# A change to a kernel

A Trainium2 kernel in raw Bass. Each change is traced through the code before it is run; then its result is given, and at the end why.

## The inputs

The reference program's inputs, by name, type and shape:

~~~text
x: float32 [32, 64, 256]
ctx_768: float32 [32, 1601, 192]
mask_BxS2_bk0: bool [32, 1601]
mask_BxS2_bf1: bool [32, 1601]
L0_xattn_ln_x_g: float32 [192]
L0_xattn_ln_x_b: float32 [192]
L0_xattn_ln_l_g: float32 [256]
L0_xattn_ln_l_b: float32 [256]
L0_xattn_qn_g: float32 [64]
L0_xattn_kn_g: float32 [64]
L0_xattn_Wq: float32 [256, 256]
L0_xattn_Wkv: float32 [512, 192]
L0_xattn_Wlkv: float32 [512, 256]
L0_xattn_Wo: float32 [256, 256]
L0_xattn_bo: float32 [256]
L0_attn_Wq: float32 [256, 256]
L0_attn_bq: float32 [256]
L0_attn_Wk: float32 [256, 256]
L0_attn_bk: float32 [256]
L0_attn_Wv: float32 [256, 256]
L0_attn_bv: float32 [256]
L0_attn_Wg: float32 [256, 256]
L0_attn_bg: float32 [256]
L0_attn_Wo: float32 [256, 256]
L0_attn_bo: float32 [256]
L0_ffn_w1: float32 [1024, 256]
L0_ffn_conv_w: float32 [1024, 1, 3]
L0_ffn_conv_b: float32 [1024]
L0_ffn_w2: float32 [256, 1024]
L1_xattn_Wq: float32 [256, 256]
L1_xattn_Wk: float32 [192, 256]
L1_xattn_Wv: float32 [192, 256]
L1_xattn_Wo: float32 [256, 256]
L1_attn_Wqk: float32 [256, 128]
L1_attn_bqk: float32 [128]
L1_attn_gamma: float32 [2, 128]
L1_attn_beta: float32 [2, 128]
L1_attn_Wv: float32 [256, 256]
L1_attn_bv: float32 [256]
L1_attn_rel_emb: float32 [32, 1]
L1_ffn_wg: float32 [256, 8]
L1_ffn_W1: float32 [8, 256, 1024]
L1_ffn_b1: float32 [8, 1024]
L1_ffn_W2: float32 [8, 1024, 256]
L1_ffn_b2: float32 [8, 256]
~~~

## The kernel

This version passes the check below. Parts that the changes do not touch are left out, as marked.

~~~python
import numpy as np
import concourse.bass as bass
from concourse import mybir
from contextlib import ExitStack
from itertools import zip_longest
F32 = mybir.dt.float32
F32R = mybir.dt.float32r
BF16 = mybir.dt.bfloat16
U8 = mybir.dt.uint8
U32 = mybir.dt.uint32
I32 = mybir.dt.int32
ALU = mybir.AluOpType
# ... lines 13 to 20 left out
def nth(batch, per_batch, k):
    return batch * per_batch + (k + 1)
class Chain:
    def __init__(self, engine, sem):
        self.engine, self.sem, self.before, self.base, self.k = engine, sem, 0, 0, 0
# ... lines 26 to 36 left out
def wait_apart(engine):
    engine.nop(nofuse=True)
# ... lines 39 to 43 left out
class Memory:
# ... lines 45 to 47 left out
    def sbuf(self, name, shape, dtype=F32):
        return self.ctx.enter_context(self.nc.sbuf_tensor(f"{self.stage}_{name}", shape, dtype))
    def psum(self, name, shape, dtype=F32):
        return self.ctx.enter_context(self.nc.psum_tensor(f"{self.stage}_{name}", shape, dtype))
    def sem(self, name):
        if name not in self.sems:
            self.sems[name] = self.nc.alloc_semaphore(f"{self.stage}_{name}")
        return self.sems[name]
# ... lines 56 to 62 left out
class Stream:
    def __init__(self, m, number):
        self.m, self.number = m, number
    def sbuf(self, name, shape, dtype=F32):
        return self.m.sbuf(f"{name}{self.number}", shape, dtype)
    def psum(self, name, shape, dtype=F32):
        return self.m.psum(f"{name}{self.number}", shape, dtype)
    def sem(self, name):
        return self.m.sem(f"{name}{self.number}")
# ... lines 72 to 110 left out
def by_token(nc, out, xT, w, halves=2):
# ... lines 112 to 115 left out
def by_dim(nc, out, xT, w, halves=2):
# ... lines 117 to 124 left out
def latent_projections(nc, consts, x, ln_g, ln_b, qn_g, kn_g, WqT, WlkvT, qT, klT, vl):
    N, D = x.shape
    GT = GROUP * TOK
    with ExitStack() as ctx:
        m = Memory(nc, ctx, "lp")
        sem = m.sem
# ... lines 131 to 191 left out
        def _(act):
            load_exp_and_ln(nc)
            act.wait_ge(sem("const_in"), 112)
            def work(b, r):
# ... lines 196 to 212 left out
                nc.scalar.activation(b.rn[:], b.rn[:], ACT.Exp, scale=-0.5).then_inc(b.sem("rn"), 1)
                yield
                act.wait_ge(b.sem("qT_ps"), r + 1)
                nc.scalar.activation(b.qkT[:, 0], b.pT[:], ACT.Copy).then_inc(b.sem("qT"), 1)
# ... lines 217 to 282 left out
KEYS = 124
CHUNKS = [(0, 4), (4, 3), (7, 3), (10, 3)]
NKT = 13
def latent_cross_attention(nc, consts, ctx_x, ctxT, mask, g, b, WkvT, qT, klT, vl, oT):
    NB, S2, DC = ctx_x.shape
    H = DC // 2
    PAD = NKT * KEYS
    LAST = S2 - (NKT - 1) * KEYS
    L = qT.shape[1] // NB
# ... lines 292 to 294 left out
    with ExitStack() as ctx:
        m = Memory(nc, ctx, "xa")
        sem = m.sem
# ... lines 298 to 338 left out
        augk = m.sbuf("augk", [96, 2, PAD + L], BF16)
        augq = m.sbuf("augq", [96, 256], BF16)
        maxes = m.sbuf("maxes", [128, 2, 2, 5])
        most = m.sbuf("most", [128, 2])
        neghi = m.sbuf("neghi", [128, 2], BF16)
        negmax = m.sbuf("negmax", [128, 2, 65])
        junk = m.sbuf("junk", [128, 2, 4 * KEYS], BF16)
        P = m.sbuf("P", [128, 2, 512])
# ... lines 347 to 351 left out
        ring = [m.psum(f"ring{k}", [128, 512]) for k in range(4)]
        sc = [m.psum(f"sc{k}", [128, 512]) for k in range(2)]
# ... lines 354 to 368 left out
        for kind, c in ROUNDS:
# ... lines 370 to 385 left out
        PLACE = {f[0]: n for n, f in enumerate(FILLS) if f}
# ... lines 387 to 416 left out
        def upto(engine, name, value):
            if not (isinstance(value, int) and value <= 0):
                engine.wait_ge(sem(name), value)
# ... lines 420 to 424 left out
        def _(sp):
# ... lines 426 to 476 left out
            def step(kind, c, n, s):
# ... lines 478 to 481 left out
                if kind == "PV" and c in (1, 3, 4, 6):
                    if there(n + 3):
                        sp.wait_ge(sem("pv"), nth(n, 7, c))
# ... lines 485 to 497 left out
        def _(pool):
# ... lines 499 to 501 left out
            nc.gpsimd.memset(bwide[:], 0.0).then_inc(sem("set"), 1)
# ... lines 503 to 508 left out
            nc.gpsimd.memset(negmax[:], 0.0).then_inc(sem("set"), 1)
            pool.wait_ge(sem("set"), 2)
            nc.gpsimd.memset(augk[0:1, :, :], 1.0)
            nc.gpsimd.memset(negmax[:, :, 64:65], 1.0).then_inc(sem("set"), 1)
            pool.wait_ge(sem("set"), 3)
            nc.gpsimd.memset(augk[32:33, :, :], 1.0).then_inc(sem("set"), 1)
            pool.wait_ge(sem("set"), 4)
            def step(kind, c, n, s):
                p, t = s % 2, s % DEEP
                if kind == "Q":
                    pool.wait_ge(sem("small_in"), 80 * (n + 1))
                    if not early(n, 2):
                        pool.wait_ge(sem("pv"), (n - 1) * 7)
# ... lines 522 to 527 left out
                    nc.gpsimd.tensor_scalar(augk[64:65, p, 0:PAD], mask8[64:65, t, :], -1.0, -MASKED, ALU.add, ALU.mult).then_inc(sem("augk"), 1)
                    pool.wait_ge(sem("augk"), nth(n, 1, 0))
# ... lines 530 to 546 left out
        def _(act):
            load_exp_and_ln(nc)
            act.wait_ge(sem("set"), 2)
            nc.scalar.activation(sig[:].rearrange("p t n -> p (t n)"), zero[:], ACT.Copy)
            nc.scalar.activation(wls[64:96, :], zero[64:96, 0:256], ACT.Copy).then_inc(sem("cleared"), 1)
# ... lines 552 to 554 left out
            nc.scalar.activation(bh[64:67, :], wk[64:67, 2, :], ACT.Copy).then_inc(sem("wh"), 1)
            act.wait_ge(sem("set"), 4)
            def step(kind, c, n, s):
# ... lines 558 to 560 left out
                if kind == "YA":
# ... lines 562 to 567 left out
                    nc.scalar.activation(raw[0:KEYS, t, t0:t0 + nt, DC], lnv[0:KEYS, t0:t0 + nt], ACT.Exp, scale=0.5).then_inc(sem("sigma"), 1)
                    act.wait_ge(sem("sigma"), nth(n, 4, c))
                    nc.scalar.activation(sig[0:KEYS, t0:t0 + nt, 64:67:2],
                                         raw[0:KEYS, t, t0:t0 + nt, DC].unsqueeze(2).to_broadcast([KEYS, nt, 2]), ACT.Copy).then_inc(sem("sighi"), 1)
                if kind == "SE":
# ... lines 573 to 576 left out
                    nc.scalar.activation(xhs[64:96, k0:k0 + W], ring[f % 4][64:96, 0:W], ACT.Copy).then_inc(sem("srow"), 1)
                if kind == "X":
# ... lines 579 to 581 left out
                    nc.scalar.activation(xh[:, k0:k0 + W], xTr[:, 0, k0:k0 + W], ACT.Copy).then_inc(sem("xhi"), 1)
# ... lines 583 to 596 left out
                if kind == "R":
# ... lines 598 to 601 left out
                    nc.scalar.activation(r, r, ACT.Exp, scale=-0.5).then_inc(sem("krn0"), 1)
                if kind == "KT":
                    for h in range(2):
                        f = PLACE["KT", c, h]
                        act.wait_ge(sem("kT_ps"), nth(n, 8, 2 * c + h))
                        if h == 0 and c == 0 and not early(n, 2):
                            act.wait_ge(sem("pv"), (n - 1) * 7)
                        nc.scalar.activation(kT[:, p, h, k0:k0 + W], ring[f % 4][:, 0:W], ACT.Copy).then_inc(sem("kT_out"), 1)
                if kind == "M":
# ... lines 611 to 613 left out
                    nc.scalar.activation(augq[0:65, :], ring[f % 4][0:65, 0:256], ACT.Copy).then_inc(sem("augq"), 1)
                if kind == "B":
                    act.wait_ge(sem("s_ps"), nth(n, 7, c))
# ... lines 617 to 625 left out
                    i.then_inc(sem("exped"), 1)
# ... lines 627 to 633 left out
                if kind == "F2":
# ... lines 635 to 638 left out
                    nc.scalar.activation(o_sb[:, p], ring[f % 4][:, 0:256].rearrange("p (o q) -> p o q", o=2), ACT.Copy).then_inc(sem("o_sb"), 1)
            schedule(step, act)
        @block.tensor
        def _(pe):
# ... lines 643 to 665 left out
            def step(kind, c, n, s):
# ... lines 667 to 669 left out
                if kind == "ST":
                    pe.wait_ge(sem("siglo"), nth(n, 4, c))
                    bank = room((kind, c, 0), n)
# ... lines 673 to 675 left out
                if kind == "K":
# ... lines 677 to 679 left out
                    for h2 in range(2):
                        bank = room((kind, c, h2), n)
                        for t in range(2 * h2, min(nt, 2 * h2 + 2)):
                            keys = slice(k0 + t * KEYS, k0 + (t + 1) * KEYS)
# ... lines 684 to 690 left out
                if kind == "KT":
                    pe.wait_ge(sem("khat"), nth(n, 4, c))
                    for o in range(2):
                        bank = room((kind, c, o), n)
# ... lines 695 to 698 left out
                if kind == "A":
                    pe.wait_ge(sem("kTr"), nth(n, 4, c))
                    pe.wait_ge(sem("q_r"), nth(n, 1, 0))
                    for o in range(2):
                        bank = room((kind, c, o), n)
                        nc.tensor.matmul(bank[:, 0:W], qblkr[:, p, o, :], kTr[:, c % 2, o, 0:W], start=True, stop=True).then_inc(sem("a_ps"), 1)
                if kind == "AL":
                    bank = room((kind, c, 0), n)
# ... lines 707 to 709 left out
                if kind == "M":
                    pe.wait_ge(sem("negmax"), nth(n, 1, 0))
                    bank = room((kind, c, 0), n)
# ... lines 713 to 715 left out
                if kind == "B":
                    s_ = sc[(c + p) % 2]
                    if c == 0:
                        pe.wait_ge(sem("augq"), nth(n, 1, 0))
                        pe.wait_ge(sem("augk"), nth(n, 1, 0))
# ... lines 721 to 730 left out
                    i.then_inc(sem("s_ps"), 1)
                if kind == "PV":
                    pe.wait_ge(sem("exped"), nth(n, 7, c))
# ... lines 734 to 745 left out
                    i.then_inc(sem("pv"), 1)
                if kind == "F1":
                    pe.wait_ge(sem("accn"), nth(n, 1, 0))
                    bank = room((kind, c, 0), n)
# ... lines 750 to 754 left out
                if kind == "F2":
                    pe.wait_ge(sem("accT"), nth(n, 1, 0))
                    bank = room((kind, c, 0), n)
# ... lines 758 to 765 left out
        def _(dve):
# ... lines 767 to 769 left out
            dve.wait_ge(sem("set"), 1)
# ... lines 771 to 777 left out
            v.tensor_copy(wf[H:H + 1, 1, :], sc[0][H:H + 1, :]).then_inc(sem("wf"), 1)
# ... lines 779 to 786 left out
            def step(kind, c, n, s):
# ... lines 788 to 801 left out
                if kind == "YB":
                    dve.wait_ge(sem("sighi"), nth(n, 4, c))
                    if not early(n, DEEP):
                        dve.wait_ge(sem("exped"), (n - 2) * 7)
                    v.tensor_scalar(nlr[0:KEYS, t3, t0:t0 + nt], lnv[0:KEYS, t0:t0 + nt], -0.5, None, ALU.mult)
                    v.tensor_tensor(sig[0:KEYS, t0:t0 + nt, 65], raw[0:KEYS, t3, t0:t0 + nt, DC], sig[0:KEYS, t0:t0 + nt, 64].bitcast(F32),
                                    ALU.subtract).then_inc(sem("siglo"), 1)
                if kind == "X":
# ... lines 810 to 813 left out
                    v.tensor_tensor(xhl[64:128, cols], xTr[0:64, 1, cols], xhl[0:64, cols].bitcast(F32), ALU.subtract).then_inc(sem("xlo"), 1)
# ... lines 815 to 828 left out
                if kind == "A":
                    if c == 0:
                        dve.wait_ge(sem("mbias"), nth(n, 1, 0))
                    for o in range(2):
# ... lines 833 to 836 left out
                        v.tensor_tensor_reduce(out=junk[:, o, 0:W], in0=ring[f % 4][:, 0:W], in1=mbias[:, p, k0:k0 + W],
                                               scale=1.0, scalar=-3.0e38, op0=ALU.add, op1=ALU.max,
                                               accum_out=maxes[:, p, o, c:c + 1]).then_inc(sem("maxed"), 1)
                if kind == "AL":
                    f = PLACE["AL", 0, 0]
                    dve.wait_ge(sem("a_ps"), nth(n, 9, 8))
                    v.tensor_reduce(maxes[:, p, :, 4], ring[f % 4][:, 0:128].rearrange("p (o k) -> p o k", o=2),
                                    AX.X, ALU.max).then_inc(sem("maxed"), 1)
                if kind == "mred":
                    dve.wait_ge(sem("maxed"), nth(n, 9, 8))
# ... lines 847 to 850 left out
                    v.scalar_tensor_tensor(out=negmax[:, :, 32], in0=most[:], scalar=-1.0, in1=neghi[:], op0=ALU.mult, op1=ALU.subtract).then_inc(sem("negmax"), 1)
                if kind == "F0":
                    dve.wait_ge(sem("pv"), nth(n, 7, 6))
# ... lines 854 to 877 left out
def gated_attention_and_ffn(nc, consts, x, oT, W, x2, q3T):
    N, D = x.shape
    GT = GROUP * TOK
    S = 64
# ... lines 882 to 885 left out
    with ExitStack() as ctx:
        m = Memory(nc, ctx, "gf")
        sem = m.sem
# ... lines 889 to 891 left out
        rows = m.sbuf("rows", [128, TOK])
# ... lines 893 to 1012 left out
        def _(pool):
            nc.gpsimd.memset(rows[:], 0.0).then_inc(sem("zero"), 1)
            nc.gpsimd.memset(mhalf[:], -0.5)
            nc.gpsimd.memset(ones[:], 1.0)
            nc.gpsimd.memset(padded[:], 0.0).then_inc(sem("set"), 1)
            pool.wait_ge(sem("zero"), 1)
            wait_apart(pool)
            nc.gpsimd.memset(rows[0:1], 1.0).then_inc(sem("row0"), 1)
            pool.wait_ge(sem("row0"), 1)
            wait_apart(pool)
            nc.gpsimd.memset(rows[32:33], 1.0).then_inc(sem("row0"), 1)
            pool.wait_ge(sem("row0"), 2)
            pool.wait_ge(sem("first_in"), FIRST)
            pool.wait_ge(sem("set"), 1)
# ... lines 1027 to 1041 left out
        def _(act):
            act.wait_ge(sem("first_in"), FIRST)
            nc.scalar.activation(identb[:], ident[:], ACT.Copy).then_inc(sem("identb"), 1)
            nc.scalar.activation(bhl[:], braw[:], ACT.Copy).then_inc(sem("bhi"), 1)
            act.wait_ge(sem("row0"), 2)
            nc.scalar.activation(rowsr[:], rows[:], ACT.Copy).then_inc(sem("rowsr"), 1)
            def attention(g):
                yield 7.5
                act.wait_ge(sem("lT_ps"), 2 * g + 1)
                nc.scalar.activation(lT[:], dim(pB), ACT.Copy).then_inc(sem("lT"), 1)
# ... lines 1052 to 1065 left out
                nc.scalar.activation(vb[:], tok(pA), ACT.Copy).then_inc(sem("vb"), 1)
# ... lines 1067 to 1071 left out
                nc.scalar.activation(lT[:], dim(pB), ACT.Copy, scale=0.5).then_inc(sem("lT"), 1)
            def ffn(g):
                if g == 0:
# ... lines 1075 to 1077 left out
                    nc.scalar.activation(h2r[:], w2[:], ACT.Abs, accum_out=wsum[:, 1:2]).then_inc(sem("wsum"), 1)
                yield 1
                act.wait_ge(sem("s_ps"), 2 * g + 1)
                if g:
                    act.wait_ge(sem("hs"), g * NF)
                nc.scalar.activation(srow[:], pH[:, 0:GT], ACT.Copy).then_inc(sem("srow"), 1)
                yield 1.8
                act.wait_ge(sem("xqT_ps"), g + 1)
                nc.scalar.activation(xqT[:], pE[:, 0:GT].bitcast(BF16).rearrange("p (k n) -> p k n", k=2), ACT.Copy).then_inc(sem("xqT"), 1)
# ... lines 1087 to 1100 left out
                act.wait_ge(sem("s_ps"), 2 * g + 2)
                nc.scalar.activation(srow2[:], pF[:, 0:GT], ACT.Copy).then_inc(sem("srow2"), 1)
                yield 35
                act.wait_ge(sem("l2_ps"), g + 1)
                nc.scalar.activation(lT2[:], dim(pG), ACT.Copy).then_inc(sem("lT2"), 1)
# ... lines 1106 to 1109 left out
                nc.scalar.activation(q3[:, g % 2], dim(pG), ACT.Copy, scale=0.25).then_inc(sem("q3"), 1)
            groups(attention, ffn)
        @block.tensor
        def _(pe):
# ... lines 1114 to 1162 left out
            def ffn(g):
                if g == 0:
                    yield -28
                    pe.wait_ge(sem("set"), 1)
# ... lines 1167 to 1173 left out
                i.then_inc(sem("s_ps"), 1)
# ... lines 1175 to 1202 left out
                i.then_inc(sem("s_ps"), 1)
# ... lines 1204 to 1221 left out
        def _(dve):
# ... lines 1223 to 1225 left out
            dve.wait_ge(sem("set"), 1)
            dve.wait_ge(sem("bhi"), 1)
            chain.step(v.tensor_tensor(blo[32:64], braw[32:64], bhl[32:64].bitcast(F32), ALU.subtract))
# ... lines 1229 to 1238 left out
            def normed(b, tag, X, Y, r):
                dve.wait_ge(sem(tag + "_rstd"), r)
                newton_rsqrt(chain, v, b.rstd[:], b.var[:], b.tmp[:])
                for t in range(GROUP):
                    i = v.tensor_scalar(Y[:, t, :], X[:, t, :], b.moments[:, t, 0:1], b.rstd[:, t:t + 1], ALU.subtract, ALU.mult)
                i.then_inc(sem(tag + "_norm"), 1)
            def attention(g):
# ... lines 1246 to 1287 left out
                if g >= 2:
                    dve.wait_ge(sem("s_ps"), 2 * (g - 1))
# ... lines 1290 to 1296 left out
                v.tensor_scalar(xq[:, g % 2], ln[:], ROUND, None, ALU.subtract).then_inc(sem("xq"), 1)
            def ffn(g):
                X = x1[:, g % 2]
                if g == 0:
# ... lines 1301 to 1306 left out
                    for k, (w, wq) in enumerate(((w1, w1q), (w2, w2q))):
                        yield -20 + 8 * k
                        chain.step(v.tensor_scalar(scr, w[:].rearrange("p a b -> p (a b)"), wscale[:, k:k + 1], ROUND, ALU.mult, ALU.add))
                        chain.step(v.tensor_scalar(scr, scr, ROUND, 1.0, ALU.subtract, ALU.min))
# ... lines 1311 to 1343 left out
                for f in range(0, NF, 2):
# ... lines 1345 to 1352 left out
                    v.tensor_scalar(h2q[:, f:f + 2], h2r[:, f:f + 2], ROUND, ROUND, ALU.add, ALU.subtract).then_inc(sem("h2q"), 1)
# ... lines 1354 to 1365 left out
def wide_cross_attention(nc, consts, ctxT, mask, Wkv, qT, oT):
    NB, DC, S2 = ctxT.shape
    H = DC // 2
    W2 = S2 + S2 % 2
    LAST = S2 - (NKT - 1) * KEYS
    L = qT.shape[1] // NB
# ... lines 1372 to 1377 stand in the diff
        sem = m.sem
        ident = m.sbuf("ident", [128, 128])
        raw = m.sbuf("raw", [128, 2, W2])
# ... lines 1381 to 1384 left out
        khi = m.sbuf("khi", [128, 2, 2, W2], F32R)
        klo = m.sbuf("klo", [128, 2, 2, W2], F32R)
        val = m.sbuf("val", [128, 2, NKT, NH, VW])
        qf = m.sbuf("qf", [128, 2, 4 * L])
        qhi = m.sbuf("qhi", [128, 2, 2, 4 * L], F32R)
        qlo = m.sbuf("qlo", [128, 2, 2, 4 * L], F32R)
        mask8 = m.sbuf("mask8", [128, W2], U8)
        some = m.sbuf("some", [128, 2])
        count = m.sbuf("count", [128, 1])
# ... lines 1394 to 1404 stand in the diff
        accs = m.sbuf("accs", [128, 256])
# ... lines 1406 to 1412 stand in the diff
                  ("A", 5), ("B", 4), ("A", 6), ("B", 5), ("A", 7), ("X", 3), ("V1", 0), ("V0", 1), ("PV", 3), ("PV", 4),
                  ("A", 8), ("B", 6), ("A", 9), ("B", 7), ("A", 10), ("Sn", 0), ("K", 3), ("V1", 1), ("Qn", 0), ("PV", 5), ("PV", 6),
                  ("A", 11), ("B", 8), ("A", 12), ("B", 9), ("Xn", 0), ("Sn", 1), ("V0", 2), ("V1", 2), ("PV", 7), ("PV", 8),
                  ("A", 13), ("B", 10), ("A", 14), ("B", 11), ("A", 15), ("Sn", 2), ("V0", 3), ("V1", 3), ("mred", 0), ("PV", 9), ("PV", 10),
                  ("B", 12), ("Q1n", 0), ("Xn", 1), ("Kn", 0), ("M", 0), ("PV", 11), ("PV", 12), ("F0", 0)]
        OF_B = ("B", "PV", "F0")
# ... lines 1419 to 1421 left out
        for kind, c in ROUNDS[turn:] + ROUNDS[:turn]:
# ... lines 1423 to 1428 left out
            elif kind == "A":
                FILLS += [((kind, c, o), "maxed", 32, 2 * c + o, 0) for o in range(2)]
            elif kind == "M":
                FILLS += [((kind, c, 0), "augq", 1, 0, -1)]
            elif kind == "F1":
                FILLS += [((kind, c, 0), "lden", 1, 0, -2)]
        while len(FILLS) % len(ring):
            FILLS.append(None)
        PLACE = {f[0]: n for n, f in enumerate(FILLS) if f}
# ... lines 1438 to 1471 left out
        def pbuf(c, p):
            return PBUF[NKT * p + c]
        def back(c, p):
            t = NKT * p + c
            return next(d for d in range(1, 2 * NKT) if PBUF[t - d] == PBUF[t])
        def first(n, *more):
            return isinstance(n, int) and n == 0 and all(more)
# ... lines 1479 to 1487 stand in the diff
            sp.dma_start(ident[:], consts["ident"]).then_inc(sem("const_in"), 16)
            sp.dma_start(sel[:], consts["sel"]).then_inc(sem("const_in"), 16)
            for rows, k, dims in ((slice(0, 128), 0, slice(0, 128)), (slice(0, 64), 1, slice(128, 192)),
                                  (slice(64, 128), 1, slice(0, 64)), (slice(0, 128), 2, slice(64, 192))):
                sp.dma_start(w_raw[rows, k, :], Wkv[dims, :]).then_inc(sem("const_in"), 16)
            sp.wait_ge(sem("zeroed"), 1)
            def load_ctx(c, n):
                k0, w = columns(c)
                w = min(w, S2 - k0)
                for k, (d0, d1) in enumerate(((0, 128), (128, DC))):
# ... lines 1498 to 1509 left out
            def step(kind, c, n, p):
# ... lines 1511 to 1515 left out
                if kind == "L":
                    sp.wait_ge(sem("xlo"), nth(n - 1, 4, c))
                    wait_apart(sp)
# ... lines 1519 to 1525 stand in the diff
                    sp.wait_ge(sem("o_sb"), nth(n, 1, 0))
                    dst = oT[:, bass.ds(n * L, L)].rearrange("(g j d) i -> j d g i", j=4, d=16)
                    for j in range(4):
# ... lines 1529 to 1534 left out
        def _(pool):
            nc.gpsimd.memset(raw[:], 0.0)
            nc.gpsimd.memset(mask8[:], 0)
            nc.gpsimd.memset(qf[:], 0.0).then_inc(sem("zeroed"), 1)
# ... lines 1539 to 1552 stand in the diff
                    wait_apart(pool)
                    nc.gpsimd.tensor_scalar(some[:, 0:1], count[:], 1.0, None, ALU.min)
                    nc.gpsimd.tensor_scalar(some[:, 1:2], count[:], 1.0, -MASKED, ALU.min, ALU.mult).then_inc(sem("some"), 1)
                    pool.wait_ge(sem("some"), nth(n, 1, 0))
                    if not (isinstance(n, int) and n < 2):
                        pool.wait_ge(sem("maxed"), (n - 1) * 32)
                    wait_apart(pool)
# ... lines 1560 to 1570 stand in the diff
        def _(act):
# ... lines 1572 to 1578 stand in the diff
                    act.wait_ge(sem(f"raw_in{c}"), (n + 1) * 32)
                    if not first(n):
                        act.wait_ge(sem("v_ps"), nth(n - 1, 8, 2 * c + 1))
                    nc.scalar.activation(xst[:, 0, k0:k0 + w], raw[:, 0, k0:k0 + w], ACT.Copy)
                    nc.scalar.activation(xst[0:64, 1, k0:k0 + w], raw[0:64, 1, k0:k0 + w], ACT.Copy).then_inc(sem("xhi"), 1)
                if kind == "K":
                    k0, w = columns(c)
                    for o in range(2):
# ... lines 1587 to 1593 stand in the diff
                    if not first(n):
                        act.wait_ge(sem("some"), n)
                    nc.scalar.activation(mcopy[:], mask8[:], ACT.Copy, accum_out=count[:]).then_inc(sem("counted"), 1)
# ... lines 1597 to 1610 stand in the diff
                    f = PLACE["V", c, h]
                    act.wait_ge(sem("v_ps"), nth(n, 8, 2 * c + h))
                    if h == 0 and c == 0 and not (isinstance(n, int) and n < 2):
                        act.wait_ge(sem("pv"), (n - 1) * NKT)
                    t = t0 + 2 * h
                    nk = min(2, nt - 2 * h)
# ... lines 1617 to 1627 stand in the diff
                        act.wait_ge(sem("o_sb"), n)
                    nc.scalar.activation(accs[:], acc[:], ACT.Copy).then_inc(sem("accs"), 1)
                if kind == "F1":
                    f = PLACE["F1", 0, 0]
                    act.wait_ge(sem("den_ps"), nth(n, 1, 0))
                    nc.scalar.activation(den[:], ring[f % 3][:, 0:256], ACT.Ln).then_inc(sem("lden"), 1)
                    act.wait_ge(sem("lden"), nth(n, 1, 0))
                    nc.scalar.activation(den[:], den[:], ACT.Exp, scale=-1.0).then_inc(sem("rden"), 1)
            schedule(step, act)
        @block.tensor
        def _(pe):
            pe.wait_ge(sem("const_in"), 96)
            pe.wait_ge(sem("wlo"), 1)
            def room(key, n):
# ... lines 1642 to 1652 left out
                upto(pe, name, nth(b + off, per, j))
                return ring[f % 3]
            def project(out, x, w, by_key):
                for k, (a, part) in enumerate(((0, whi), (0, wlo), (1, whi), (1, wlo), (2, whi))):
# ... lines 1657 to 1659 left out
            def step(kind, c, n, p):
                if kind == "K":
                    k0, w = columns(c)
                    pe.wait_ge(sem("xlo"), nth(n, 4, c))
                    for o in range(2):
                        bank = room((kind, c, o), n)
                        i = project(bank[:, 0:w], slice(k0, k0 + w), slice(128 * o, 128 * o + 128), False)
                        i.then_inc(sem("k_ps"), 1)
                if kind in ("V0", "V1"):
# ... lines 1669 to 1671 left out
                    bank = room(("V", c, h), n)
                    for k in range(min(2, nt - 2 * h)):
                        t = t0 + 2 * h + k
                        w = KEYS if t < NKT - 1 else LAST
                        i = project(bank[0:w, 256 * k:256 * k + 256], slice(t * KEYS, t * KEYS + w), slice(256, 512), True)
                    i.then_inc(sem("v_ps"), 1)
                if kind == "A":
                    k0, w = columns(c // 4)
                    o, s = c % 4 // 2, c % 2
# ... lines 1681 to 1715 stand in the diff
                    if c == 0:
                        pe.wait_ge(sem("val"), nth(n, 8, 7))
                        if first(n):
# ... lines 1719 to 1721 left out
                    for h in range(NH):
                        j, g = h % 4, h // 4
                        i = nc.tensor.matmul(acc[32 * j:32 * j + VW, 64 * g:64 * g + 64], val[0:w, p, c, h, :],
                                             P[0:w, pbuf(c, p), place(h):place(h) + 64], start=c == 0 and g == 0, stop=c == NKT - 1, skip_group_check=True)
                    i.then_inc(sem("pv"), 1)
                if kind == "F1":
                    pe.wait_ge(sem("accs"), nth(n, 1, 0))
                    if isinstance(n, int) and n >= NB - 2:
                        for name, per in (("maxed", 32), ("val", 8), ("klo", 8), ("augq", 1)):
                            pe.wait_ge(sem(name), per * NB)
                        pe.wait_ge(sem("lden"), n)
                        bank = ring[PLACE["F1", 0, 0] % 3]
                    else:
                        bank = room((kind, c, 0), n)
                    nc.tensor.matmul(bank[:, 0:256], sel[:], accs[:], start=True, stop=True).then_inc(sem("den_ps"), 1)
            schedule(step, pe)
        @block.vector
        def _(dve):
            v = nc.vector
            chain = Chain(dve, sem("dve"))
# ... lines 1742 to 1748 stand in the diff
                    dve.wait_ge(sem("xhi"), nth(n, 4, c))
                    cols = slice(k0, k0 + w)
                    hi = [xst[:, k, cols].bitcast(F32) for k in range(2)]
                    v.tensor_tensor(xst[64:128, 1, cols], raw[0:64, 0, cols], hi[0][0:64], ALU.subtract)
                    v.tensor_tensor(xst[0:64, 2, cols], raw[64:128, 0, cols], hi[0][64:128], ALU.subtract)
                    v.tensor_tensor(xst[64:128, 2, cols], raw[0:64, 1, cols], hi[1][0:64], ALU.subtract).then_inc(sem("xlo"), 1)
                if kind == "K":
                    k0, w = columns(c)
                    for o in range(2):
                        f = PLACE["K", c, o]
                        dve.wait_ge(sem("khi"), nth(n, 8, 2 * c + o))
                        v.tensor_tensor(klo[:, p, o, k0:k0 + w], ring[f % 3][:, 0:w],
                                        khi[:, p, o, k0:k0 + w].bitcast(F32), ALU.subtract).then_inc(sem("klo"), 1)
                if kind == "Q2":
                    dve.wait_ge(sem("qhi"), nth(n, 1, 0))
# ... lines 1764 to 1769 stand in the diff
                        f = PLACE["A", c, k]
                        dve.wait_ge(sem("a_ps"), nth(n, 32, 2 * c + k))
                        if not first(n, c == 0):
                            dve.wait_ge(sem("maxed"), nth(n, 32, 2 * c + k - 2))
# ... lines 1774 to 1789 stand in the diff
                        dve.wait_ge(sem(f"o_out{p}"), 32 * n - 32 * p)
                    v.tensor_tensor(o_sb[:, p, :], accs[:], den[:], ALU.mult).then_inc(sem("o_sb"), 1)
            schedule(step, dve, chain, 2 * STEADY)
# ... lines 1793 to 1798 left out
def laplacian_attention_and_router(nc, consts, x2, oT, W, x4, xn, logits, buf):
    N, D = x2.shape
    GT = GROUP * TOK
    S = 64
    R = N // (2 * GT)
    E = W["wg"].shape[1]
    with ExitStack() as ctx:
        m = Memory(nc, ctx, "la")
        sem = m.sem
        ident = m.sbuf("ident", [128, 128])
        half = m.sbuf("half", [128, 128])
# ... lines 1810 to 1822 left out
        for b in streams:
# ... lines 1824 to 1841 left out
            b.pA, b.pB, b.pC, b.pD = (b.psum(f"p{k}", [128, 512]) for k in "ABCD")
# ... lines 1843 to 1848 left out
        def halves(w):
            return w.rearrange("(k p) n -> p k n", p=128)
        loads = [(ident[:], consts["ident"]), (half[:], consts["half"]), (buckets[:], consts["buckets"]), (rel[:], W["rel"].partition_broadcast(128)),
                 (wo[:], halves(W["Wo3"])), (wqk[:], halves(W["Wqk"])), (wv[:], halves(W["Wv4"])), (wg[:], halves(W["wg"])),
# ... lines 1853 to 1896 left out
        def _(act):
            act.wait_ge(sem("const_in"), NL)
            def work(b, r):
# ... lines 1900 to 1904 left out
                nc.scalar.activation(b.lT[:], dim(b.pB), ACT.Copy).then_inc(b.sem("lT"), 1)
# ... lines 1906 to 1917 left out
                nc.scalar.activation(b.lT[:], dim(b.pB), ACT.Copy).then_inc(b.sem("lT"), 1)
# ... lines 1919 to 1921 left out
                nc.scalar.activation(b.lg[:], b.pD[:, 0:GROUP * E].rearrange("p (t e) -> p t e", e=E), ACT.Copy).then_inc(b.sem("lg"), 1)
# ... lines 1923 to 1963 left out
        def _(dve):
# ... lines 1965 to 1975 left out
            def work(b, r):
# ... lines 1977 to 2008 left out
                v.scalar_tensor_tensor(out=b.attn[:], in0=b.num[:], scalar=1.0, in1=half[:].unsqueeze(1).to_broadcast([128, GROUP, 128]), op0=ALU.add, op1=ALU.mult).then_inc(b.sem("attn"), 1)
# ... lines 2010 to 2022 left out
def routed_experts(nc, consts, x4, xn, logits, W, buf, ybuf, out):
    N, D = x4.shape
# ... lines 2025 to 2031 left out
    NW = 6
    assert TE * ROWS == CAP
    with ExitStack() as ctx:
        m = Memory(nc, ctx, "ex")
        sem = m.sem
        ident = m.sbuf("ident", [128, 128])
        upto = m.sbuf("upto", [128, 128])
# ... lines 2039 to 2065 left out
        pX = m.psum("pX", [128, 2, 512])
        pH = m.psum("pH", [128, 4, 512])
        pY = m.psum("pY", [128, 2, 512])
# ... lines 2069 to 2071 left out
        def weights_in(sp, e):
            at, s = e % NW, sem(f"w_in{e % NW}")
            sp.dma_start(w1[:, at], W["W1"][e].rearrange("(k p) n -> p k n", p=128)).then_inc(s, 16)
            sp.dma_start(w2[:, at], W["W2"][e].rearrange("(k p) n -> p k n", p=128)).then_inc(s, 16)
            sp.dma_start(b2[:, at], W["b2"][e].partition_broadcast(128)).then_inc(s, 16)
# ... lines 2077 to 2080 left out
        def _(sp):
            sp.dma_start(lg[:], logits.rearrange("(t p) e -> p t e", p=TOK)).then_inc(sem("lg_in"), 16)
            for dst, src in ((ident[:], consts["ident"]), (upto[:], consts["upto"]), (order[:], consts["order"]), (b1[:], W["b1"])):
# ... lines 2084 to 2109 left out
        def _(act):
            act.wait_ge(sem("shifted"), 1)
            nc.scalar.activation(ex[:], ex[:], ACT.Exp).then_inc(sem("exp"), 1)
            act.wait_ge(sem("const_in"), 64)
            def expert(e, par):
                act.wait_ge(sem("xT_ps"), e + 1)
                nc.scalar.activation(xeT[:, par], pX[:, :, 0:CAP], ACT.Copy).then_inc(sem("xT"), 1)
# ... lines 2117 to 2124 left out
        def _(pe):
            pe.wait_ge(sem("const_in"), 64)
            pe.wait_ge(sem("oh"), 1)
            pe.wait_ge(sem("set"), 1)
            flat = oh[:].rearrange("p t e -> p (t e)")
            nc.tensor.matmul(pH[:, 0, 0:NT * E], ones[:], flat, start=True, stop=True)
            nc.tensor.matmul(pH[:, 1, 0:NT * E], upto[:], flat, start=True, stop=True).then_inc(sem("rank_ps"), 1)
            pe.wait_ge(sem("ranked"), 1)
            def expert(e):
                i, par, at = e // 2, e % 2, e % NW
# ... lines 2135 to 2156 left out
        def _(pool):
            nc.gpsimd.memset(ones[:], 1.0).then_inc(sem("set"), 1)
# ... lines 2159 to 2170 left out
        def _(dve):
# ... lines 2172 to 2177 left out
            v.tensor_tensor(ex[:], lg[:], wide(mx[:]), ALU.subtract).then_inc(sem("shifted"), 1)
# ... lines 2179 to 2210 left out
            def expert(e):
                i, par, at = e // 2, e % 2, e % NW
# ... lines 2213 to 2217 left out
                v.tensor_tensor(ye[:, par, 2], pY[0:ROWS, 1, 0:D], b2[0:ROWS, at], ALU.add).then_inc(sem("ye"), 1)
# ... lines 2219 to 2227 left out
def relative_buckets(seq_len, buckets=32, max_distance=128):
    at = np.arange(seq_len)
# ... lines 2230 to 2248 left out
def perceiver(nc, a, out):
    N, D = a["x"].shape
# ... lines 2251 to 2253 left out
        return nc.dram_tensor(name, shape, F32, kind="Internal").ap()
# ... lines 2255 to 2264 left out
def layout(i):
    x, ctx = i["x"], i["ctx_768"]
    B, S, D = x.shape
    F = i["L0_ffn_w1"].shape[0]
    E = i["L1_ffn_b1"].shape[0]
    def halves(v):
# ... lines 2271 to 2291 left out
def kernel(**inputs):
# ... lines 2293 to 2295 left out
    B, S, D = given["x"].shape
# ... lines 2297 to 2303 left out
~~~

## The check

Each version is built for the chip and then run in the instruction-level simulator with its race detector on. The run must end, and the outputs must be finite and agree with the reference within bounds. A version can fail by a data race, a semaphore race, a deadlock, NaN or inf, wrong values, a read of memory that it has not written, or a refusal by the build. The simulator fills memory that was never written with NaN and refuses most reads of bytes that still belong to an earlier tile.

## Change 1, to the kernel above

~~~diff
--- before.py
+++ after.py
@@ -1372,6 +1372,7 @@
     NP = 8
     NH = 16
     VW = 17
+    NPAIR = (NKT + 1) // 2
     STEADY = 14
     with ExitStack() as ctx:
         m = Memory(nc, ctx, "xb")
@@ -1394,11 +1395,11 @@
         mcopy = m.sbuf("mcopy", [128, W2], BF16)
         mbias = m.sbuf("mbias", [128, 2, W2], BF16)
         augk = m.sbuf("augk", [128, 2, W2], BF16)
-        augq = m.sbuf("augq", [128, 2, 512], BF16)
+        augq = m.sbuf("augq", [128, 2, 256], BF16)
         maxes = m.sbuf("maxes", [128, 2, NP, 4])
         most = m.sbuf("most", [128, NP])
         neghi = m.sbuf("neghi", [128, NP], BF16)
-        negmax = m.sbuf("negmax", [128, 4, 128])
+        negmax = m.sbuf("negmax", [128, 2, 128])
         junk = m.sbuf("junk", [128, 2, 4 * KEYS], BF16)
         P = m.sbuf("P", [128, 4, 1024])
         sel = m.sbuf("sel", [128, 128])
@@ -1406,7 +1407,7 @@
         den = m.sbuf("den", [128, 256])
         o_sb = m.sbuf("o_sb", [128, 2, 256])
         ring = [m.psum(f"ring{k}", [128, 512]) for k in range(3)]
-        sc = [m.psum(f"sc{k}", [128, 1024]) for k in range(2)]
+        sc = m.psum("sc", [128, 4, 512])
         acc = m.psum("acc", [128, 256])
         ROUNDS = [("Ln", 0), ("Ln", 1), ("A", 0), ("B", 0), ("A", 1), ("B", 1), ("A", 2), ("X", 2), ("K", 1), ("F1", 0), ("PV", 0),
                   ("A", 3), ("B", 2), ("A", 4), ("B", 3), ("S", 3), ("K", 2), ("V0", 0), ("F2", 0), ("Q2", 0), ("PV", 1), ("PV", 2),
@@ -1479,9 +1480,13 @@
         def upto(engine, name, value):
             if not (isinstance(value, int) and value <= 0):
                 engine.wait_ge(sem(name), value)
+        def strip(k, s):
+            return 2 * k + s
+        def rows(r):
+            return slice(32 * r, 32 * r + 32)
         def place(h):
             g, j = h // 4, h % 4
-            return 512 * (g % 2) + 256 * (g // 2) + 64 * j
+            return 256 * strip(g % 2, j // 2) + 128 * (g // 2) + 64 * (j % 2)
         block = ctx.enter_context(nc.Block())
         @block.sync
         def _(sp):
@@ -1519,7 +1524,7 @@
                     load_ctx(c, n)
                 if kind == "Q2" and not last:
                     sp.wait_ge(sem("qlo"), nth(n, 1, 0))
-                    sp.wait_ge(sem("augk"), nth(n, 2, 1))
+                    sp.wait_ge(sem("augk"), nth(n, 4, 3))
                     wait_apart(sp)
                     load_small(n + 1)
                 if kind == "F2":
@@ -1539,14 +1544,12 @@
             nc.gpsimd.memset(augk[:], 0.0)
             nc.gpsimd.memset(negmax[:], 0.0).then_inc(sem("set"), 1)
             pool.wait_ge(sem("set"), 1)
-            nc.gpsimd.memset(augk[0:2, :, :], 1.0).then_inc(sem("set"), 1)
-            pool.wait_ge(sem("set"), 2)
-            nc.gpsimd.memset(augk[64:66, :, :], 1.0).then_inc(sem("set"), 1)
-            pool.wait_ge(sem("set"), 3)
-            for k in range(2):
-                nc.gpsimd.memset(negmax[:, :, 64 * k + 32:64 * k + 33], 1.0)
+            for r in range(4):
+                nc.gpsimd.memset(augk[32 * r:32 * r + 3, :, :], 1.0).then_inc(sem("set"), 1)
+                pool.wait_ge(sem("set"), 2 + r)
+                nc.gpsimd.memset(negmax[:, :, 32 * r:32 * r + 1], 1.0)
             nc.gpsimd.memset(val[:], 1.0).then_inc(sem("set"), 1)
-            pool.wait_ge(sem("set"), 4)
+            pool.wait_ge(sem("set"), 6)
             def step(kind, c, n, p):
                 if kind == "Q":
                     pool.wait_ge(sem("counted"), nth(n, 1, 0))
@@ -1560,11 +1563,12 @@
                     nc.gpsimd.tensor_scalar(mbias[:, p, :], mask8[:], -1.0, some[:, 1:2], ALU.add, ALU.mult).then_inc(sem("mbias"), 1)
                     pool.wait_ge(sem("mbias"), nth(n, 1, 0))
                     if not (isinstance(n, int) and n < 2):
-                        pool.wait_ge(sem("s_ps"), (n - 1) * NKT)
+                        pool.wait_ge(sem("s_ps"), (n - 1) * NPAIR)
                     wait_apart(pool)
-                    for k, r in enumerate((32, 96)):
+                    for k in range(4):
+                        r = 32 * k
                         nc.gpsimd.tensor_scalar(augk[r:r + 1, p, :], mask8[r:r + 1, :], -1.0, some[r:r + 1, 1:2], ALU.add, ALU.mult).then_inc(sem("augk"), 1)
-                        pool.wait_ge(sem("augk"), nth(n, 2, k))
+                        pool.wait_ge(sem("augk"), nth(n, 4, k))
                         wait_apart(pool)
             schedule(step, pool)
         @block.scalar
@@ -1572,7 +1576,7 @@
             load_exp_and_ln(nc)
             act.wait_ge(sem("const_in"), 96)
             nc.scalar.activation(whi[:], w_raw[:], ACT.Copy).then_inc(sem("whi"), 1)
-            act.wait_ge(sem("set"), 4)
+            act.wait_ge(sem("set"), 6)
             def step(kind, c, n, p):
                 if kind == "S":
                     k0, w = columns(c)
@@ -1587,7 +1591,7 @@
                         f = PLACE["K", c, o]
                         act.wait_ge(sem("k_ps"), nth(n, 8, 2 * c + o))
                         if o == 0 and c == 0 and not (isinstance(n, int) and n < 2):
-                            act.wait_ge(sem("s_ps"), (n - 1) * NKT)
+                            act.wait_ge(sem("s_ps"), (n - 1) * NPAIR)
                         nc.scalar.activation(khi[:, p, o, k0:k0 + w], ring[f % 3][:, 0:w], ACT.Copy).then_inc(sem("khi"), 1)
                 if kind == "Q":
                     act.wait_ge(sem("small_in"), (n + 1) * 9 * 16)
@@ -1597,14 +1601,14 @@
                 if kind == "Q1":
                     act.wait_ge(sem("some"), nth(n, 1, 0))
                     if not (isinstance(n, int) and n < 2):
-                        act.wait_ge(sem("s_ps"), (n - 1) * NKT)
+                        act.wait_ge(sem("s_ps"), (n - 1) * NPAIR)
                     nc.scalar.activation(qhi[:, p], qf[:], ACT.Copy, scale=some[:, 0:1]).then_inc(sem("qhi"), 1)
                 if kind == "M":
                     f = PLACE["M", 0, 0]
                     act.wait_ge(sem("m_ps"), nth(n, 1, 0))
                     if not (isinstance(n, int) and n < 2):
-                        act.wait_ge(sem("s_ps"), (n - 1) * NKT)
-                    nc.scalar.activation(augq[:, p, :], ring[f % 3][:], ACT.Copy).then_inc(sem("augq"), 1)
+                        act.wait_ge(sem("s_ps"), (n - 1) * NPAIR)
+                    nc.scalar.activation(augq[:, p, :], ring[f % 3][:, 0:256], ACT.Copy).then_inc(sem("augq"), 1)
                 if kind in ("V0", "V1"):
                     t0, nt = CHUNKS[c]
                     h = int(kind == "V1")
@@ -1617,11 +1621,13 @@
                     w = KEYS if t < NKT - 1 else LAST
                     nc.scalar.activation(val[0:w, p, t:t + nk, :, 0:16].rearrange("p t h d -> p (t h) d"),
                                          ring[f % 3][0:w, 0:256 * nk].rearrange("p (a d) -> p a d", d=16), ACT.Copy).then_inc(sem("val"), 1)
-                if kind == "B":
-                    w = KEYS if c < NKT - 1 else LAST
-                    act.wait_ge(sem("s_ps"), nth(n, NKT, c))
-                    upto(act, "pv", nth(n, NKT, c - back(c, p)))
-                    nc.scalar.activation(P[0:w, pbuf(c, p), :], sc[(c + p) % 2][0:w, :], ACT.Exp).then_inc(sem("exped"), 1)
+                if kind == "B" and (c % 2 or c == NKT - 1):
+                    act.wait_ge(sem("s_ps"), nth(n, NPAIR, c // 2))
+                    for t in range(c - c % 2, c + 1):
+                        w = KEYS if t < NKT - 1 else LAST
+                        upto(act, "pv", nth(n, NKT, t - back(t, p)))
+                        half = slice(256 * (t % 2), 256 * (t % 2) + 256)
+                        nc.scalar.activation(P[0:w, pbuf(t, p), :].rearrange("p (r n) -> p r n", r=4), sc[0:w, :, half], ACT.Exp).then_inc(sem("exped"), 1)
                 if kind == "F0":
                     act.wait_ge(sem("pv"), nth(n, NKT, NKT - 1))
                     if not first(n):
@@ -1681,35 +1687,37 @@
                     pe.wait_ge(sem("khi"), nth(n, 8, 2 * (c // 4) + o))
                     pe.wait_ge(sem("qhi"), nth(n, 1, 0))
                     for k in range(2):
-                        half = slice(64 * k, 64 * k + 64)
+                        r = rows(strip(k, s))
                         bank = room((kind, c, k), n)
-                        i = nc.tensor.matmul(bank[:, 0:w], qhi[half, p, o, 128 * s:128 * s + 128], khi[half, p, o, k0:k0 + w], start=True, stop=True)
+                        i = nc.tensor.matmul(bank[:, 0:w], qhi[r, p, o, 128 * s:128 * s + 128], khi[r, p, o, k0:k0 + w], start=True, stop=True)
                         i.then_inc(sem("a_ps"), 1)
                 if kind == "M":
                     pe.wait_ge(sem("negmax"), nth(n, 1, 0))
                     bank = room((kind, c, 0), n)
-                    for a in range(4):
+                    for a in range(2):
                         i = nc.tensor.transpose(bank[:, 128 * a:128 * a + 128], negmax[:, a, :], ident[:])
                     i.then_inc(sem("m_ps"), 1)
                 if kind == "B":
-                    s = sc[(c + p) % 2]
                     w = KEYS if c < NKT - 1 else LAST
                     keys = slice(c * KEYS, c * KEYS + w)
+                    at = 256 * (c % 2)
                     if c == 0:
                         pe.wait_ge(sem("augq"), nth(n, 1, 0))
-                        pe.wait_ge(sem("augk"), nth(n, 2, 1))
+                        pe.wait_ge(sem("augk"), nth(n, 4, 3))
                         pe.wait_ge(sem("qlo"), nth(n, 1, 0))
                         pe.wait_ge(sem("klo"), nth(n, 8, 7))
-                    upto(pe, "exped", nth(n, NKT, c - 2))
-                    halves = [slice(64 * k, 64 * k + 64) for k in range(2)]
-                    for k, half in enumerate(halves):
-                        nc.tensor.matmul(s[0:w, 512 * k:512 * k + 512], augk[half, p, keys], augq[half, p, :], start=True, stop=True)
+                    if c % 2 == 0:
+                        upto(pe, "exped", nth(n, NKT, c - 1))
+                    for r in range(4):
+                        nc.tensor.matmul(sc[0:w, r, at:at + 256], augk[rows(r), p, keys], augq[rows(r), p, :], start=True, stop=True)
                     for kk, q in ((khi, qhi), (khi, qlo), (klo, qhi)):
                         for o in range(2):
-                            for k, half in enumerate(halves):
-                                i = nc.tensor.matmul(s[0:w, 512 * k + 256 * o:512 * k + 256 * o + 256], kk[half, p, o, keys], q[half, p, o, :],
+                            for r in range(4):
+                                i = nc.tensor.matmul(sc[0:w, r, at + 128 * o:at + 128 * o + 128], kk[rows(r), p, o, keys],
+                                                     q[rows(r), p, o, 128 * (r % 2):128 * (r % 2) + 128],
                                                      start=False, stop=True, skip_group_check=True)
-                    i.then_inc(sem("s_ps"), 1)
+                    if c % 2 or c == NKT - 1:
+                        i.then_inc(sem("s_ps"), 1)
                 if kind == "PV":
                     w = KEYS if c < NKT - 1 else LAST
                     pe.wait_ge(sem("exped"), nth(n, NKT, c))
@@ -1742,7 +1750,7 @@
             v.memset(acc[:], 0.0).then_inc(sem("acc0"), 1)
             dve.wait_ge(sem("whi"), 1)
             v.tensor_tensor(wlo[:], w_raw[:], whi[:].bitcast(F32), ALU.subtract).then_inc(sem("wlo"), 1)
-            dve.wait_ge(sem("set"), 4)
+            dve.wait_ge(sem("set"), 6)
             def step(kind, c, n, p):
                 if kind == "X":
                     k0, w = columns(c)
@@ -1764,6 +1772,7 @@
                     v.scalar_tensor_tensor(out=qlo[:, p], in0=qf[:], scalar=some[:, 0:1], in1=qhi[:, p].bitcast(F32), op0=ALU.mult, op1=ALU.subtract).then_inc(sem("qlo"), 1)
                 if kind == "A":
                     k0, w = columns(c // 4)
+                    o, s = c % 4 // 2, c % 2
                     if c == 0:
                         dve.wait_ge(sem("mbias"), nth(n, 1, 0))
                     for k in range(2):
@@ -1774,16 +1783,16 @@
                         wait_apart(chain.engine)
                         v.tensor_tensor_reduce(out=junk[:, k, 0:w], in0=ring[f % 3][:, 0:w], in1=mbias[:, p, k0:k0 + w],
                                                scale=1.0, scalar=-3.0e38, op0=ALU.add, op1=ALU.max,
-                                               accum_out=maxes[:, p, 2 * (c % 4) + k, c // 4:c // 4 + 1]).then_inc(sem("maxed"), 1)
+                                               accum_out=maxes[:, p, 4 * o + strip(k, s), c // 4:c // 4 + 1]).then_inc(sem("maxed"), 1)
                 if kind == "mred":
                     dve.wait_ge(sem("maxed"), nth(n, 32, 31))
                     if not first(n):
                         dve.wait_ge(sem("m_ps"), n)
-                    parts = negmax[:].rearrange("p a (k x) -> p (a k) x", x=64)
+                    parts = negmax[:].rearrange("p o (r x) -> p (o r) x", x=32)
                     chain.step(v.tensor_reduce(most[:], maxes[:, p], AX.X, ALU.max))
                     chain.step(v.tensor_scalar(neghi[:], most[:], -1.0, None, ALU.mult))
-                    v.tensor_copy(parts[:, :, 0], neghi[:])
-                    v.scalar_tensor_tensor(out=parts[:, :, 1], in0=most[:], scalar=-1.0, in1=neghi[:], op0=ALU.mult, op1=ALU.subtract).then_inc(sem("negmax"), 1)
+                    v.tensor_copy(parts[:, :, 1], neghi[:])
+                    v.scalar_tensor_tensor(out=parts[:, :, 2], in0=most[:], scalar=-1.0, in1=neghi[:], op0=ALU.mult, op1=ALU.subtract).then_inc(sem("negmax"), 1)
                 if kind == "F2":
                     dve.wait_ge(sem("rden"), nth(n, 1, 0))
                     if not (isinstance(n, int) and n < 2):
~~~

### Trace

1. Hunks in order.
- `NPAIR = (NKT + 1) // 2` = 7.
- `augq` becomes [128, 2, 256] and `negmax` [128, 2, 128].
- `sc` becomes one PSUM tensor [128, 4, 512].
- `strip`, `rows` are new; `place` is remapped.
- SP waits `augk` at 4 per batch.
- Pool setup: four strips of ones in `augk`, columns `32*r` of `negmax`, `set` ends at 6.
- Pool "Q": `s_ps` at `NPAIR` per batch, four mask rows, `augk` +4.
- Act: `set` 6, three `s_ps` waits rescaled, `augq` copies 256 columns.
- Act "B": runs once per pair of key tiles and reads `sc[0:w, :, half]`.
- PE "A": operands on 32-row strips. "M": two transposes.
- PE "B": four row strips, column offset `at`, new `exped` wait, `s_ps` once per pair.
- DVE: `set` 6, `maxes` index remapped, `negmax` columns 1 and 2 of each strip.

2. Space. `sc` is 4 × 2 KiB = 4 banks, as two [128, 1024] tensors were. With three ring banks and `acc` the total is 8. SBUF shrinks. Each matmul output is 256 or 128 fp32 inside bank `r`.

3. `set`. One increment from `negmax`, four from the loop (2, 3, 4, 5, each awaited by `2 + r`), one from `val`: 6, matching all three waits. The column memsets of `negmax` follow `pool.wait_ge(sem("set"), 1)` and precede the `val` memset, the same placement as the removed loop. The memsets start at partitions 0, 32, 64, 96.

4. `augk`. The ones at rows 32r..32r+2 are complete at `set` 6, before row 32r is overwritten by the mask bias. Increments are 4 per batch, each awaited singly by `nth(n, 4, k)`; SP and PE wait for `4n+4`. The counts agree.

5. Bias rows. `negmax[:, a, 32r]` = 1, column 32r+1 = `neghi`, 32r+2 = the remainder, with `parts` index `4a + r`. After the transpose, `augq` row 32r is ones and pairs with the mask row; rows 32r+1 and 32r+2 pair with ones in `augk`. DVE stores the maximum at `4 * o + strip(k, s)`, and PE "A" uses `rows(strip(k, s))` with the same `o`. Block `128*a` of `augq` lands on columns `at + 128*o`. The indices match.

6. Queries and `place`. "A" takes columns `128*s` on strip `2k+s`; "B" takes `128 * (r % 2)`, which is `s`. For h = 0: strip 0, place 0. For h = 6: g = 1, j = 2, strip 3, place 768. For h = 15: g = 3, j = 3, place 768 + 128 + 64 = 960, ending at 1024. This fits `P` viewed as r = 4 of 256. Whether the heads j = 2, 3 are nonzero only on the second strip depends on `load_small`, which is left out.

7. Row tiles. The four "B" matmuls of one group write banks r = 0..3, one bank per strip, and a bank of `sc` only ever sees its own strip. The Trainium skill, page "TensorE: Matmul & The Clock Gate", allows tile positions at 0/32/64/96, so `rows(3)` is legal. In "A" the two k go to different ring banks through `room`, whose body is partly left out.

8. Accumulation bits. Tiles c = 0 and c = 1 share banks: `at` = 0 and 256. Tile 0 opens with `start=True`, adds three terms per 128 columns, and is finished before tile 1 issues. The Trainium skill, page "PSUM — Partial Sum Buffer", states that a first matmul clears the bits of the whole bank but not the data, and that matmuls start and complete in program order. Tile 1's `start=True` therefore leaves tile 0's sums readable, and nothing accumulates onto them later.

9. PE against Act on `sc`. PE raises `s_ps` at c = 1, 3, …, 11, 12: seven per batch. Act waits `nth(n, 7, c // 2)`: 1 at c = 1, 4 at c = 7, 7 at c = 12. `exped` still counts 13 per batch. PE at even c waits `13n + c`: at n = 0, c = 0 the value is 0 and is skipped; c = 2 waits 2 (tiles 0, 1 read); c = 12 waits 12; n = 1, c = 0 waits 13, tile 12 read. Odd c needs no wait, because Act touches the pair only after that tile's `s_ps`. No bank is shared in time. At c = 12 the loop covers t = 12 only, columns 0:256, rows `LAST`, all written.

10. Rescaled waits. `(n - 1) * NPAIR` is the last `s_ps` of batch n−2, the previous reader of parity `p`; this equals the old meaning.

11. Does pairing create a cycle among PE "B", Act "B" and PE "PV"? PV c needs `exped` 13n+c+1. Order: B0, B1, PV0, B2, B3, PV1, PV2, B4, B5, PV3, PV4, B6, B7, PV5, PV6, B8, B9, PV7, PV8, B10, B11, PV9, PV10, B12, PV11, PV12. PV0 follows B1, PV2 follows B3, PV4 follows B5, PV10 follows B11, PV12 follows B12. Every PV stands after the "B" that produces its tile. PE's B2 waits on Act's B1, which stands earlier.

12. Act's `pv` wait, `upto(act, "pv", nth(n, NKT, t - back(t, p)))`. At Act's B3 (t = 2, 3) only PV0 precedes; at B5 (t = 4, 5) PV0..2; at B7 (t = 6, 7) PV0..4. If the four `P` buffers strictly rotate, back = 4: t = 5 needs PV1, t = 7 needs PV3, t = 11 needs PV7, t = 12 needs PV8, all earlier. The definition of `PBUF` is left out. The wait value per tile is unchanged from the passing version. Odd tiles and tile 12 are exponentiated at the same place as before, even tiles one "B" later. A later place has at least as many PVs behind it, so every `pv` wait remains satisfiable for any `PBUF`.

13. Does delaying the even tiles block anything? Between B(even) and B(odd) stand only "A" steps, which have no Act part in the printed lines and wait on `khi`, `qhi` and `room`. Step 11 shows no PV in those gaps. PE's new wait at even c requires Act's B(c−1); Act reaches it after steps that need only PE work from before that place. At c = 0 Act's B12 of the prior batch needs `s_ps` and earlier PVs only. No cycle forms.

14. Act neighbours. The two Exp activations write `pbuf(t, p)` for adjacent t and read disjoint halves; each adds 1 to `exped` in the FIFO order that the PSUM page gives for ScalarE. PV t waits for exactly its own count. If the two buffers coincided, back = 1 would already have made Act wait for PV0 at B1.

15. DVE and "M". `parts[:, :, 1]` and `[:, :, 2]` are disjoint from the ones; `m_ps` guards the rewrite. The transposes write columns 0:256 of the ring bank, and Act copies exactly `[:, 0:256]`. The new name `rows` is shadowed only inside the SP function, where the loop makes it local.

16. Weighing. No fault follows from the printed lines. The riskiest new access is PE's write into `sc` banks that Act read for the previous pair, closed by `upto(pe, "exped", nth(n, NKT, c - 1))`, with `act.wait_ge(sem("s_ps"), nth(n, NPAIR, c // 2))` closing the other direction. Residual doubt lies in consecutive "A" strips reusing a ring bank, in the unseen layout of `qf`, and in the two groups sharing a bank. The version is expected to pass.

Verdict before the run: it passes the check (chance of passing: 66 in 100).

### Result

The version failed with a data race.

~~~text
RaceCondition: Serialization hazard (Pool instruction with Q7 core 2 writing SBUF partitions 32-47 then Pool instruction with Q7 core 0 writing SBUF partitions 32-47): the earlier instruction is Pool instruction #568 and engine Pool is only synchronized with Pool instructions through #567 when the current instruction issues; two Q7 cores both reading, or both writing, the same 16 SBUF partitions at the same time can corrupt data and hang the Pool engine (seen on trn2 hardware). Make the Pool engine wait for the earlier instruction's completion before it issues the current one.
Earlier instruction:
I-24561 :  PL Memset wait:S[xb_set]>=2 out=[dt.float32@xb_negmax_set:[[256, 128], [128, 2]]] mode=Const constant=1065353216 
Current instruction:
I-24562 :  PL Memset out=[dt.bfloat16@xb_augk_set+102528:[[3204, 3], [1, 3204]]] mode=Const constant=16256  update:S[xb_set]++1
~~~

## Trying a fix

The message names two Pool memsets: #568, the earlier one, over `negmax` on all 128 partitions, and the current one on `augk` partitions 32 to 34. Q7 cores count from each operand's start partition, so core 2 writes 32-47 in the first and core 0 in the second. In the setup loop, r = 0 waits for `set` 2, which covers only #567, the `augk` memset at partition 0. `nc.gpsimd.memset(negmax[:, :, 32 * r:32 * r + 1], 1.0)` follows without an increment, and r = 1 starts its `augk` memset. The removed code set `negmax` only after its last strip. The pairs at 64 and 96 repeat the slip. Moving all column memsets behind the awaited strips cures all three and keeps `set` at 6; extra increments would change three waits.

~~~diff
--- before.py
+++ after.py
@@ -1548,4 +1548,5 @@
                 nc.gpsimd.memset(augk[32 * r:32 * r + 3, :, :], 1.0).then_inc(sem("set"), 1)
                 pool.wait_ge(sem("set"), 2 + r)
+            for r in range(4):
                 nc.gpsimd.memset(negmax[:, :, 32 * r:32 * r + 1], 1.0)
             nc.gpsimd.memset(val[:], 1.0).then_inc(sem("set"), 1)
~~~

Between the four `augk` memsets there is now no full-height memset, and each is awaited through `set` 2 to 5. The `negmax` and `val` memsets that follow all start at partition 0, so every core keeps its own 16 partitions. The total stays 6, and no space is added. The race stopped the run in setup, so a second fault in the pairing of `sc`, or in left-out lines, could still show. The printed counts and indices agree, which favours a pass. Chance of passing: 82 in 100.

The patched version passed the check.

The run confirms the cause for the reported pair and that the pairing of `sc` passes; it was not made on a chip. The patch cures the fault with no new wait and gives up only the interleaving of the `negmax` columns with the strips. The pairs at 64 and 96 were never reported on their own. "Extra increments would change three waits" counts too few: the loop's `pool.wait_ge(sem("set"), 2 + r)` would change as well.

## Why change 1 failed

The deciding rule comes from the message: two Q7 cores must not both write, or both read, the same 16 partitions at once, even when the two instructions touch different tensors. The Trainium skill, page "GPSIMD Engine Reference", adds that consecutive Pool instructions are no barrier between cores. Before the change, `pool.wait_ge(sem("set"), 3)` kept the `negmax` columns behind both awaited strips. Whether the cores meet on a chip depends on timing.

The trace in hindsight. Step 3 went wrong: "The column memsets of `negmax` follow `pool.wait_ge(sem("set"), 1)` and precede the `val` memset, the same placement as the removed loop." The placement differs, since the new memsets interleave with the strips.

The step counted `set` correctly to 6 and noted starts at "0, 32, 64, 96". It never listed the Pool queue in order, and it did not ask whether writes to different tensors on one engine need ordering. Unrolling two trips would have shown the unawaited neighbour.

The printed code also signals the rule: the removed `augk[64:66]` memset, `augk[32:33]` and `rows[32:33]` each stand between waits on the preceding and on their own completion.

Step 16's "No fault follows from the printed lines" is therefore false. The counts in steps 6, 9 and 11 hold on recount, and the lines behind step 16's residual doubts stand unchanged in the patched version.

To carry over. When a change reorders or merges GpSimd instructions that start at different partitions, unroll the loop and check each one against every earlier one whose completion has not been awaited. Where different Q7 cores would both write, or both read, the same 16 partitions, the later instruction needs a wait that covers the completion of the earlier one, or an explicit drain between them, even if they touch different tensors. A write starting at partition 32 after a 128-partition write is one such pair.
